# A change to a kernel

A Trainium2 kernel in Tile for eight cores. Each change is traced through the code before it is run; then its result is given, and at the end why.

## The inputs

From the reference program:

~~~python
kernel_name = 'mk_conv_preact_d2_conv_nchw256_r2_2fc7af'
~~~

The reference program's inputs, by name, type and shape, before any split over the cores:

~~~text
x: bfloat16 [4, 128, 48, 48]
L0_conv_w_offset: bfloat16 [27, 128, 3, 3]
L0_conv_b_offset: bfloat16 [27]
L0_conv_w_conv: bfloat16 [128, 128, 3, 3]
L0_conv_b_conv: bfloat16 [128]
L0_conv_gamma: bfloat16 [128]
L0_conv_beta: bfloat16 [128]
L1_conv_weight: bfloat16 [128, 128, 3, 3]
L1_conv_bias: bfloat16 [128]
~~~

## The kernel

This version passes the check below.

~~~python
import contextlib
import ml_dtypes
import numpy as np
import concourse.bass as bass
from concourse import mybir
from concourse.libnrt import PhysicalAddress, get_dma_mask_from_physical, logical_to_physical_core_id
BF = mybir.dt.bfloat16
F32 = mybir.dt.float32
ACT = mybir.ActivationFunctionType
ALU = mybir.AluOpType
ALL8 = [list(range(8))]
def input_shard_spec():
    return {"x": (("core_a", "core_b"), None, None, None)}
def V(ap, off, dims):
    return bass.AP(ap.tensor, ap.offset + off, [list(ap.ap[0])] + [list(d) for d in dims])
H = W = 48
HW = H * W
PR, PC = 30, 56
NP = 24 * 48
NF = 4
FC = NP // NF
def kernel(tc, ins, outs):
    nc = tc.nc
    x, out = ins["x"], outs[0]
    p = np.arange(128)
    pr, pc = (p % 32) // 8, p % 8
    by = np.zeros((128, 10, 10), np.float32)
    bx = np.zeros((128, 10, 16), np.float32)
    for k in range(9):
        by[:, k] = (pr + k // 3 + 2)[:, None] - np.arange(10)[None]
        bx[:, k] = (pc + k % 3 + 3)[:, None] - np.arange(16)[None]
    GRP, GRP2, SELB, SELG, ONE, EPS, CB, NCST = 260, 388, 516, 518, 526, 654, 656, 676
    NDVE, NACT = 1536, 768
    cst = np.zeros((128, NCST), np.float32)
    cst[:, :100] = by.reshape(128, 100)
    cst[:, 100:260] = bx.reshape(128, 160)
    same = (p[:, None] // 4 == p[None] // 4).astype(np.float32)
    cst[:, GRP:GRP + 128] = same * (0.25 * NDVE / HW)
    cst[:, GRP2:GRP2 + 128] = same * (0.25 / HW)
    for r in range(16):
        cst[r, SELB + r % 2] = (-1.0 if r % 2 == 0 else 1.0) / 8.0
        cst[r, SELG + 2 * (r // 4) + r % 2] = (-1.0 if r % 2 == 0 else 1.0) / 2.0
    cst[16, SELB + 1] = 1.0
    cst[16, SELG + 1 : SELG + 8 : 2] = 1.0
    cst[0, ONE:ONE + 128] = 1.0
    cst[0, EPS + 1] = 1e-5
    cst[:, CB:CB + 8] = (pr + 2)[:, None] - np.arange(8)[None]
    cst[:, CB + 8:CB + 20] = (pc + 2)[:, None] - np.arange(12)[None]
    c_f = nc.inline_tensor(cst, "cst_f32")
    far = np.zeros((128, 291), np.float32)
    gy, gx = p // 32 % 2, p // 64
    for j in range(81):
        b, k, tx = j // 27, j % 27 // 3, j % 3
        far[:, j] = 8 * b + 4 * gy + pr + k // 3 - 1
        far[:, 81 + j] = far[:, j] + 24
        far[:, 162 + j] = 16 * tx + 8 * gx + pc + k % 3 - 1
    far[:, 243:291] = np.arange(48)
    c_far = nc.inline_tensor(far, "cst_far")
    c_os = nc.inline_tensor((p[:, None] % 32 == np.arange(27)[None]).astype(ml_dtypes.bfloat16), "cst_os")
    c_id = nc.inline_tensor(np.eye(128).astype(ml_dtypes.bfloat16), "cst_id")
    c_gf = nc.inline_tensor(np.concatenate([np.eye(128), same * 0.25], 1).astype(np.float32), "cst_gf")
    with (
        tc.sbuf_pool(name="const", bufs=1) as cp,
        tc.sbuf_pool(name="work", bufs=2) as wp,
        tc.psum_pool(name="pg", bufs=3) as pgp,
        tc.psum_pool(name="ms", bufs=2) as pp,
        contextlib.ExitStack() as stack,
        tc.manual_schedule(engines={mybir.EngineType.PE, mybir.EngineType.Activation, mybir.EngineType.DVE, mybir.EngineType.Pool}),
    ):
        def ps(dt=F32):
            return pp.tile([128, 512 if dt == F32 else 1024], dt, name="ms", tag="ms")
        pid_v = nc.vector.partition_id()
        half_v, img_v = pid_v % 2, pid_v // 2
        pid_p = nc.gpsimd.partition_id()
        half_p = pid_p % 2
        xr = cp.tile([128, HW], BF, name="xr")
        xd = x[:, :, :, :].rearrange("b c h w -> (b c) (h w)")
        nc.sync.dma_start(out=xr[:, 0:1024], in_=xd[:, 0:1024])
        nc.scalar.dma_start(out=xr[:, NDVE:HW], in_=xd[:, NDVE:HW])
        nc.sync.dma_start(out=xr[:, 1024:NDVE], in_=xd[:, 1024:NDVE])
        cf = cp.tile([128, NCST], F32, name="cf")
        nc.scalar.dma_start(out=cf[:], in_=c_f[:, :])
        won = cp.tile([27, 1152], BF, name="won")
        nc.sync.dma_start(out=won[:], in_=ins["L0_conv_w_offset"][:, :, :, :].rearrange("o c a b -> o (c a b)"))
        osel = cp.tile([128, 27], BF, name="osel")
        nc.sync.dma_start(out=osel[:], in_=c_os[:, :])
        ident = cp.tile([128, 128], BF, name="ident")
        nc.sync.dma_start(out=ident[:], in_=c_id[:, :])
        boff = cp.tile([32, 1], BF, name="boff")
        nc.sync.dma_start(out=boff[0:27, :], in_=ins["L0_conv_b_offset"][:].unsqueeze(1))
        wcn = cp.tile([128, 1152], BF, name="wcn")
        nc.sync.dma_start(out=wcn[:], in_=ins["L0_conv_w_conv"][:, :, :, :].rearrange("o c a b -> o (c a b)"))
        w1n = cp.tile([128, 1152], BF, name="w1n")
        nc.sync.dma_start(out=w1n[:], in_=ins["L1_conv_weight"][:, :, :, :].rearrange("o c a b -> o (c a b)"))
        vecs = cp.tile([128, 3], BF, name="vecs")
        for i, n in enumerate(("L0_conv_gamma", "L0_conv_beta", "L1_conv_bias")):
            nc.sync.dma_start(out=vecs[:, i : i + 1], in_=ins[n][:].unsqueeze(1))
        gf = cp.tile([128, 256], F32, name="gf")
        nc.sync.dma_start(out=gf[:], in_=c_gf[:, :])
        sums = wp.tile([128, 2], F32, name="sums")
        bo = cp.tile([128, 1], F32, name="bo")
        nc.gpsimd.memset(bo[:], 0.0)
        warm = wp.tile([128, 1], F32, name="warm")
        nc.scalar.activation(warm[:], bo[:], ACT.Sigmoid)
        mhalf = cp.tile([128, 1], F32, name="mhalf")
        nc.gpsimd.memset(mhalf[:], -0.5)
        zero = cp.tile([128, 512], BF, name="zero")
        nc.gpsimd.memzero(zero[:])
        def keep_warm(n):
            t = pgp.tile([128, 1024], F32, name="pg")
            for _ in range(n):
                nc.tensor.matmul(t[:, 0:512], zero[:, 0:128], zero[:], start=True, stop=True)
        keep_warm(6)
        swb = [cp.tile([128, 2880], BF, name=f"swb{i}") for i in range(2)]
        nc.vector.memset(swb[0][:].bitcast(F32), 0.0)
        xh = cp.tile([128, PR, PC], BF, name="xh")
        nc.gpsimd.memzero(xh[:])
        woT = cp.tile([128, 9, 32], BF, name="woT")
        nc.gpsimd.memzero(woT[:])
        nc.gpsimd.memset(swb[1][:].bitcast(F32), 0.0)
        xn2 = cp.tile([128, 26 * 50], BF, name="xn2")
        nc.gpsimd.memzero(xn2[:])
        nc.gpsimd.tensor_copy(bo[0:27, :], boff[0:27, :])
        def rsqrt_chain(t, tag):
            gm = cp.tile([128, 4], F32, name="gm" + tag)
            nc.vector.tensor_copy(gm[:, 0:2], t[:, 0:2])
            nc.vector.scalar_tensor_tensor(gm[:, 2:3], gm[:, 0:1], gm[:, 0:1], gm[:, 1:2], op0=ALU.mult, op1=ALU.subtract, reverse1=True)
            nc.gpsimd.tensor_tensor(gm[:, 3:4], gm[:, 2:3], mhalf[:], op=ALU.pow)
            return gm
        t = ps()
        nc.tensor.matmul(t[:, 0:2], cf[0:1, ONE:ONE + 128], cf[0:1, EPS:EPS + 2], start=True, stop=False)
        st1 = wp.tile([128, 3, 6], F32, name="st1")
        for i in range(3):
            nc.vector.bn_stats(st1[:, i, :], xr[:, i * 512 : i * 512 + 512])
        junk = wp.tile([128, NACT], BF, name="junk")
        nc.scalar.activation(junk[:], xr[:, NDVE:HW], ACT.Identity, accum_out=sums[:, 0:1])
        nc.scalar.activation(junk[:], xr[:, NDVE:HW], ACT.Square, accum_out=sums[:, 1:2])
        pid_s = nc.scalar.partition_id()
        half_s, img_s = pid_s % 2, pid_s // 2
        mv = wp.tile([128, 2], F32, name="mv")
        nc.vector.bn_aggr(mv[:], st1[:].rearrange("p a b -> p (a b)"))
        nc.vector.scalar_tensor_tensor(mv[:, 1:2], mv[:, 0:1], mv[:, 0:1], mv[:, 1:2], op0=ALU.mult, op1=ALU.add)
        nc.tensor.matmul(t[:, 0:2], cf[:, GRP2:GRP2 + 128], sums[:], start=False, stop=False)
        nc.tensor.matmul(t[:, 0:2], cf[:, GRP:GRP + 128], mv[:], start=False, stop=True)
        tw = ps(BF)
        for k in range(9):
            nc.tensor.transpose(tw[:, k * 32 : k * 32 + 27], V(won[:], k, [[9, 128]]), ident[:27, :27])
        nc.scalar.copy(woT[:, :, 0:27], V(tw[:], 0, [[32, 9], [1, 27]]))
        gm1 = gm = rsqrt_chain(t, "1")
        nc.vector.tensor_scalar(
            xh[:, bass.ds(3 - 3 * half_v, 27), 4:52],
            xr[:, bass.ds(half_v * (21 * 48), 27 * 48)].rearrange("p (r c) -> p r c", c=48),
            gm[:, 0:1], gm[:, 3:4], ALU.subtract, ALU.mult)
        def wtrans(dst, src):
            t = pgp.tile([128, 2048], BF, name="pg")
            for k in range(9):
                nc.tensor.transpose(t[:, k * 128 : k * 128 + 128], V(src[:], k, [[9, 128]]), ident[:])
            nc.scalar.copy(dst[:].rearrange("p a b -> p (a b)"), t[:, 0:1152])
        wcT = cp.tile([128, 9, 128], BF, name="wcT")
        w1T = cp.tile([128, 9, 128], BF, name="w1T")
        wtrans(wcT, wcn)
        xl = cp.tile([128, NP], BF, name="xl")
        xe = cp.tile([128, 48], BF, name="xe")
        o_my = cp.tile([128, NP], BF, name="o_my")
        ost = cp.tile([128, 4, 6], F32, name="ost")
        edge = cp.tile([128, 96], BF, name="edge")
        edges = cp.tile([128, 8 * 96], BF, name="edges")
        smine = cp.tile([2, 128], F32, name="smine")
        smine2 = cp.tile([2, 128], F32, name="smine2")
        f_all = [cp.tile([128, 8, FC], BF, name=f"f_all{i}") for i in range(NF)]
        o4, o4s, om, a, h, hm, mk, cols, xw, xp, xT, sT, pg, po = ({} for _ in range(14))
        oms = cp.tile([128, 9 * 27], F32, name="oms")
        mk0 = cp.tile([128, 10], BF, name="mk0")
        nc.gpsimd.memset(mk0[:], 0.0)
        def off_conv(b):
            o4[b] = ps() if b == 0 else pgp.tile([128, 1024], F32, name="pg")
            for rnd in range(3):
                for j, ks in enumerate(((0, 1, 2), (3, 4), (5, 6), (7, 8))):
                    if rnd < len(ks):
                        k = ks[rnd]
                        ky, kx = k // 3, k % 3
                        nc.tensor.matmul(
                            o4[b][32 * j : 32 * j + 32, 0:384], woT[:, k, :],
                            V(xh[:], (8 * b + ky + 2) * PC + kx + 3, [[8, 6], [PC, 8], [1, 8]]),
                            start=(rnd == 0), stop=(rnd == len(ks) - 1), tile_position=(0, 32 * j))
        def off_evac(b, t0, t1):
            o4s[b, t0] = wp.tile([128, 384], BF, name="o4s")
            nc.scalar.activation(o4s[b, t0][:, 0 : (t1 - t0) * 128], o4[b][:, t0 * 128 : t1 * 128], ACT.Identity, bias=bo[:])
        def off_sum(b, t0, t1):
            om[b, t0] = ps()
            for i in range(t1 - t0):
                nc.tensor.matmul(om[b, t0][:, i * 27 : i * 27 + 27], o4s[b, t0][:, i * 128 : i * 128 + 128], osel[:], start=True, stop=True)
        def off_out(b, t0, t1):
            nc.scalar.copy(oms[:, (3 * b + t0) * 27 : (3 * b + t1) * 27], om[b, t0][:, 0 : (t1 - t0) * 27])
        def last_in():
            a[4] = wp.tile([128, 260], F32, name="a0", bufs=1)
            nc.gpsimd.tensor_tensor(V(a[4][:], 0, [[20, 5], [2, 10], [1, 2]]), V(oms[:], 216, [[4, 5], [0, 10], [2, 2]]),
                                    V(cf[:], 0, [[20, 5], [1, 10], [10, 2]]), op=ALU.add)
            nc.gpsimd.tensor_tensor(V(a[4][:], 100, [[32, 5], [2, 16], [1, 2]]), V(oms[:], 217, [[4, 5], [0, 16], [2, 2]]),
                                    V(cf[:], 100, [[32, 5], [1, 16], [16, 2]]), op=ALU.add)
        def last_abs():
            nc.scalar.activation(mk0[:, 0:9], oms[:, 234:243], ACT.Sigmoid)
            nc.scalar.activation(a[4][:], a[4][:], ACT.Abs)
        def last_hats():
            h[4] = wp.tile([128, 260], BF, name="h0", bufs=1)
            nc.vector.tensor_scalar(h[4][:], a[4][:], 1.0, 0.0, ALU.subtract, ALU.min)
        def last_mask():
            hm[4] = wp.tile([128, 100], BF, name="hm0", bufs=1)
            nc.gpsimd.tensor_tensor(V(hm[4][:], 0, [[20, 5], [2, 10], [1, 2]]), V(h[4][:], 0, [[20, 5], [2, 10], [1, 2]]),
                                    V(mk0[:], 0, [[2, 5], [0, 10], [1, 2]]), op=ALU.mult)
        def last_weights():
            sw = wp.tile([128, 1600], BF, name="sw0", bufs=1)
            nc.vector.tensor_tensor(
                V(sw[:], 0, [[320, 5], [32, 10], [2, 16], [1, 2]]),
                V(hm[4][:], 0, [[20, 5], [2, 10], [0, 16], [1, 2]]),
                V(h[4][:], 100, [[32, 5], [0, 10], [2, 16], [1, 2]]), op=ALU.mult)
            sT[4] = wp.tile([128, 800], F32, name="sT0", bufs=1)
            nc.vector.transpose(sT[4][:], sw[:].bitcast(F32))
        def pair_in(q, e, src, o):
            a[q] = wp.tile([128, 360], F32, name="a", bufs=4)
            e.tensor_tensor(V(a[q][:], 0, [[16, 9], [2, 8], [1, 2]]), V(src, o, [[2, 9], [0, 8], [27, 2]]),
                            V(cf[:], CB, [[0, 9], [1, 8], [0, 2]]), op=ALU.add)
            e.tensor_tensor(V(a[q][:], 144, [[24, 9], [2, 12], [1, 2]]), V(src, o + 1, [[2, 9], [0, 12], [27, 2]]),
                            V(cf[:], CB + 8, [[0, 9], [1, 12], [0, 2]]), op=ALU.add)
        def pair_abs(q, src, o):
            nc.scalar.activation(a[q][:], a[q][:], ACT.Abs)
            mk[q] = wp.tile([128, 18], BF, name="mk")
            nc.scalar.activation(V(mk[q][:], 0, [[2, 9], [1, 2]]), V(src, o + 18, [[1, 9], [27, 2]]), ACT.Sigmoid)
        def pair_hats(q):
            h[q] = wp.tile([128, 360], BF, name="h")
            nc.vector.tensor_scalar(h[q][:], a[q][:], 1.0, 0.0, ALU.subtract, ALU.min)
        def pair_mask(q, e):
            hm[q] = wp.tile([128, 144], BF, name="hm")
            e.tensor_tensor(V(hm[q][:], 0, [[16, 9], [2, 8], [1, 2]]), V(h[q][:], 0, [[16, 9], [2, 8], [1, 2]]),
                            V(mk[q][:], 0, [[2, 9], [0, 8], [1, 2]]), op=ALU.mult)
        def pair_weights(q):
            sw = swb[q % 2]
            for ky in range(3):
                nc.vector.tensor_tensor(
                    V(sw[:], ky * 992 + 2, [[322, 3], [32, 8], [2, 12], [1, 2]]),
                    V(hm[q][:], ky * 48, [[16, 3], [2, 8], [0, 12], [1, 2]]),
                    V(h[q][:], 144 + ky * 72, [[24, 3], [0, 8], [2, 12], [1, 2]]), op=ALU.mult)
        def pair_trans(q, kys):
            if 0 in kys:
                sT[q] = wp.tile([128, 1440], F32, name="sT")
            for ky in kys:
                r0, nr = ((0, 8), (0, 10), (2, 8))[ky]
                view = [[160, 3], [1, nr * 16]]
                nc.vector.transpose(V(sT[q][:], ky * 480 + r0 * 16, view), V(swb[q % 2][:].bitcast(F32), ky * 480 + r0 * 16, view))
        def windows(n):
            b, tx = divmod(n, 3)
            xw[n] = wp.tile([128, 640], BF, name="xw", bufs=9)
            for gx in range(2):
                nc.gpsimd.tensor_copy(
                    V(xw[n][:], gx * 64, [[128, 5], [32, 2], [16, 2], [1, 16]]),
                    V(xh[:], 8 * b * PC + 16 * tx + 8 * gx, [[2 * PC, 5], [4 * PC, 2], [PC, 2], [1, 16]]))
        def xtrans(n):
            xp[n] = ps(BF)
            for jb in range(5):
                nc.tensor.transpose(xp[n][:, jb * 128 : jb * 128 + 128], xw[n][:, jb * 128 : jb * 128 + 128], ident[:])
        def xt_evac(n, e):
            xT[n] = wp.tile([128, 5, 128], BF, name="xT", bufs=6)
            (nc.scalar.copy if e is nc.scalar else e.tensor_copy)(xT[n][:].rearrange("p a b -> p (a b)"), xp[n][:, 0:640])
        def sample(n):
            pg[n] = [pgp.tile([128, 1024], F32, name="pg") for _ in range(2)]
            sb = sT[n // 2][:].bitcast(BF)
            for jb in range(5) if n == 8 else (1, 2, 3, 0, 4):
                for g in range(4):
                    sg, o = sb[32 * g : 32 * g + 32, :], (g % 2) * 512
                    if n == 8:
                        lo, hi, mov = 0, 320, V(sg, jb * 64, [[320, 5], [1, 64]])
                    else:
                        k0, k1 = (3 if jb == 4 else 0), (6 if jb == 0 else 9)
                        lo, hi = k0 * 32, k1 * 32
                        mov = V(sg, k0 * 320 + jb * 64 + n % 2, [[320, k1 - k0], [2, 32]])
                    nc.tensor.matmul(pg[n][g // 2][:, o + lo : o + hi], xT[n][32 * g : 32 * g + 32, jb, :], mov,
                                     start=(jb == (0 if n == 8 else 1)), stop=(jb == 4), tile_position=(32 * g, 0))
        def evac(n, *engines):
            b, tx = divmod(n, 3)
            if tx == 0:
                cols[b] = wp.tile([128, 10, 384], BF, name="cols")
            for i, e in enumerate(engines):
                if n == 8:
                    dst = V(cols[b][:], tx * 128 + i * 64, [[32, 2], [768, 5], [384, 2], [1, 32]])
                    src = V(pg[n][i][:], 0, [[512, 2], [64, 5], [1, 2], [2, 32]])
                else:
                    dst = V(cols[b][:], tx * 128 + i * 64, [[32, 2], [384, 9], [1, 32]])
                    src = V(pg[n][i][:], 0, [[512, 2], [32, 9], [1, 32]])
                (nc.vector.tensor_copy if e is nc.vector else nc.scalar.copy)(dst, src)
        def conv(b, t0, t1, into=None):
            po[b, t0] = ps() if into is None else po[into]
            o = 0 if into is None else (t0 - into[1]) * 128
            for k in range(9):
                nc.tensor.matmul(po[b, t0][:, o : o + (t1 - t0) * 128], wcT[:, k, :], cols[b][:, k, t0 * 128 : t1 * 128], start=(k == 0), stop=(k == 8))
        def conv_evac(b, t0, t1):
            nc.scalar.copy(V(o_my[:], b * 384 + t0 * 16, [[8, 2 * (t1 - t0)], [48, 8], [1, 8]]),
                           V(po[b, t0][:], 0, [[64, 2 * (t1 - t0)], [8, 8], [1, 8]]))
        act, dve = nc.scalar, nc.vector
        windows(0)
        windows(1)
        off_conv(0)
        off_evac(0, 0, 2)
        off_conv(1)
        off_sum(0, 0, 2)
        off_evac(0, 2, 3)
        pair_in(0, dve, om[0, 0][:], 0)
        off_evac(1, 0, 3)
        pair_abs(0, om[0, 0][:], 0)
        off_out(0, 0, 2)
        off_sum(0, 2, 3)
        off_out(0, 2, 3)
        off_sum(1, 0, 3)
        off_out(1, 0, 3)
        windows(2)
        windows(3)
        xtrans(0)
        off_conv(2)
        xt_evac(0, dve)
        pair_hats(0)
        pair_mask(0, dve)
        pair_in(1, nc.gpsimd, oms[:], 54)
        off_evac(2, 0, 3)
        pair_weights(0)
        xtrans(1)
        xt_evac(1, act)
        pair_abs(1, oms[:], 54)
        pair_trans(0, (0, 1))
        off_sum(2, 0, 3)
        off_out(2, 0, 3)
        pair_hats(1)
        pair_mask(1, nc.gpsimd)
        pair_in(2, nc.gpsimd, oms[:], 108)
        windows(4)
        windows(5)
        pair_trans(0, (2,))
        sall = cp.tile([17, 128], F32, name="sall")
        sall2 = cp.tile([17, 128], F32, name="sall2")
        vf = cp.tile([128, 3], F32, name="vf")
        sel2 = cp.tile([17, 2], F32, name="sel2")
        reach = wp.tile([128, 1], F32, name="reach")
        top = wp.tile([1, 1], F32, name="top")
        flag = wp.tile([1, 1], mybir.dt.int32, name="flag")
        for q in range(4):
            A, B = 2 * q, 2 * q + 1
            sample(A)
            if q == 3:
                conv(1, 0, 3)
            evac(A, act, act)
            if A + 2 < 9:
                xtrans(A + 2)
            if q < 2:
                pair_abs(q + 2, oms[:], 54 * (q + 2))
            if q == 2:
                last_abs()
                conv_evac(0, 0, 3)
            if A + 2 < 9:
                xt_evac(A + 2, act)
            if q < 3:
                pair_weights(q + 1)
            sample(B)
            if B + 2 < 9:
                xtrans(B + 2)
            evac(B, act, act if q < 3 else dve)
            if q == 1:
                conv(0, 0, 3)
                nc.vector.tensor_reduce(reach[:], V(oms[:], 0, [[27, 9], [1, 18]]), axis=mybir.AxisListType.XY, op=ALU.max, apply_absolute_value=True)
            if q < 3:
                pair_trans(q + 1, (0, 1))
            if q < 2:
                pair_hats(q + 2)
                pair_mask(q + 2, nc.gpsimd)
            if q == 2:
                last_hats()
                last_mask()
            if q < 3:
                pair_trans(q + 1, (2,))
            if q == 0:
                pair_in(3, nc.gpsimd, oms[:], 162)
                windows(6)
                windows(7)
            if q == 1:
                last_in()
                windows(8)
                nc.gpsimd.memset(sall[:], 1e-5)
                nc.gpsimd.memset(sall2[:], 1e-5)
                nc.gpsimd.tensor_copy(vf[:], vecs[:])
            if B + 2 < 9:
                xt_evac(B + 2, dve)
            if q == 2:
                nc.vector.bn_stats(ost[:, 0, :], po[0, 0][:, 0:384])
                t = ps()
                nc.tensor.transpose(t[0:1, 0:128], reach[:], gf[:, 0:128])
                nc.vector.tensor_reduce(top[:], t[0:1, 0:128], axis=mybir.AxisListType.X, op=ALU.max)
                nc.vector.tensor_scalar(flag[:], top[:], 2.0, None, ALU.is_gt)
                nc.gpsimd.tensor_copy(xl[:], xr[:, bass.ds(half_p * NP, NP)])
                nc.gpsimd.tensor_copy(xe[:], xr[:, bass.ds(NP - half_p * 48, 48)])
                cc = stack.enter_context(tc.collective(replica_groups=ALL8, shared_outs=[edges[:], sall[0:16, :], sall2[0:16, :]] + [f[:] for f in f_all], sems=7))
                last_weights()
                nc.vector.tensor_copy(sel2[:], cf[0:17, bass.ds(img_v * 2 + SELG, 2)])
        sample(8)
        far_off = nc.values_load(flag[:], min_val=0, max_val=1)
        conv_evac(1, 0, 3)
        conv(2, 0, 2)
        evac(8, dve, act)
        nc.vector.bn_stats(ost[:, 1, :], po[1, 0][:, 0:384])
        nc.vector.bn_stats(ost[:, 2, :], po[2, 0][:, 0:256])
        conv(2, 2, 3)
        conv_evac(2, 0, 2)
        nc.vector.bn_stats(ost[:, 3, :], po[2, 2][:, 0:128])
        conv_evac(2, 2, 3)
        with tc.If(far_off > 0):
            with (
                tc.sbuf_pool(name="far", bufs=1) as fp,
                tc.sbuf_pool(name="far2", bufs=2) as fp2,
            ):
                ft = fp.tile([128, 291], F32, name="ft")
                nc.sync.dma_start(out=ft[:], in_=c_far[:, :])
                xf = fp.tile([128, HW], BF, name="xf")
                nc.vector.tensor_scalar(xf[:], xr[:], gm1[:, 0:1], gm1[:, 3:4], ALU.subtract, ALU.mult)
                xfT = fp.tile([128, 18, 128], BF, name="xfT")
                for i in range(18):
                    t = ps(BF)
                    nc.tensor.transpose(t[:, 0:128], xf[:, i * 128 : i * 128 + 128], ident[:])
                    nc.vector.tensor_copy(xfT[:, i, :], t[:, 0:128])
                pos = fp.tile([128, 3, 81], F32, name="pos")
                def picked(o, step):
                    return V(oms[:], o, [[81, 3], [step, 9], [27, 3]])
                base = fp.tile([128, 81], F32, name="base")
                nc.vector.tensor_copy(base[:], ft[:, bass.ds(half_v * 81, 81)])
                shape = [[27, 3], [3, 9], [1, 3]]
                nc.vector.tensor_tensor(V(pos[:], 0, shape), picked(0, 2), V(base[:], 0, shape), op=ALU.add)
                nc.vector.tensor_tensor(V(pos[:], 81, shape), picked(1, 2), V(ft[:], 162, shape), op=ALU.add)
                nc.scalar.activation(V(pos[:], 162, shape), picked(18, 1), ACT.Sigmoid)
                fcols = fp.tile([128, 81 * 128], BF, name="fcols")
                with tc.For_i(0, 81) as j:
                    ah = fp2.tile([128, 96], F32, name="ah")
                    nc.vector.tensor_scalar(ah[:, 0:48], ft[:, 243:291], pos[:, 0, bass.ds(j, 1)], None, ALU.subtract)
                    nc.vector.tensor_scalar(ah[:, 48:96], ft[:, 243:291], pos[:, 1, bass.ds(j, 1)], None, ALU.subtract)
                    nc.scalar.activation(ah[:], ah[:], ACT.Abs)
                    hh = fp2.tile([128, 96], BF, name="hh")
                    nc.scalar.activation(hh[:], ah[:], ACT.Relu, bias=1.0, scale=-1.0)
                    nc.vector.tensor_scalar(hh[:, 0:48], hh[:, 0:48], pos[:, 2, bass.ds(j, 1)], None, ALU.mult)
                    fw = fp2.tile([128, HW], BF, name="fw")
                    nc.vector.tensor_tensor(fw[:].rearrange("p (r c) -> p r c", c=48), V(hh[:], 0, [[1, 48], [0, 48]]),
                                            V(hh[:], 48, [[0, 48], [1, 48]]), op=ALU.mult)
                    fwT = fp2.tile([128, 18, 128], BF, name="fwT")
                    for u, v in ((0, 8), (8, 16), (16, 18)):
                        t = ps(BF)
                        for i in range(u, v):
                            nc.tensor.transpose(t[:, (i - u) * 128 : (i - u) * 128 + 128], fw[:, i * 128 : i * 128 + 128], ident[:])
                        nc.vector.tensor_copy(fwT[:, u:v, :], V(t[:], 0, [[128, v - u], [1, 128]]))
                    t = ps()
                    for i in range(18):
                        nc.tensor.matmul(t[:, 0:128], xfT[:, i, :], fwT[:, i, :], start=(i == 0), stop=(i == 17))
                    nc.vector.tensor_copy(fcols[:, bass.ds(j * 128, 128)], t[:, 0:128])
                for b in range(3):
                    t = ps()
                    for k in range(9):
                        nc.tensor.matmul(t[:, 0:384], wcT[:, k, :], fcols[:, (b * 9 + k) * 384 : (b * 9 + k) * 384 + 384], start=(k == 0), stop=(k == 8))
                    nc.vector.tensor_copy(V(o_my[:], b * 384, [[8, 6], [48, 8], [1, 8]]), V(t[:], 0, [[64, 6], [8, 8], [1, 8]]))
                for i, (u, v) in enumerate(((0, 384), (384, 768), (768, 1024), (1024, 1152))):
                    nc.vector.bn_stats(ost[:, i, :], o_my[:, u:v])
        nc.gpsimd.tensor_copy(V(edge[:], 0, [[48, 2], [1, 48]]), V(o_my[:], 0, [[23 * 48, 2], [1, 48]]))
        omv = wp.tile([128, 2], F32, name="omv")
        nc.vector.bn_aggr(omv[:], ost[:].rearrange("p a b -> p (a b)"))
        nc.vector.scalar_tensor_tensor(omv[:, 1:2], omv[:, 0:1], omv[:, 0:1], omv[:, 1:2], op0=ALU.mult, op1=ALU.add)
        t = ps()
        nc.tensor.transpose(t[0:2, 0:128], omv[:], gf[:, 0:128])
        nc.vector.tensor_copy(smine[:], t[0:2, 0:128])
        i0 = cc.remote_dma_broadcast_einops(sall[0:16, :], smine[:], remote_sem=cc.sems[0], repeat="R p f -> S (R p) f")
        i1 = cc.remote_dma_broadcast_einops(edges[:].rearrange("p (r f) -> p r f", r=8), edge[:], remote_sem=cc.sems[1], repeat="R p f -> S p R f")
        wtrans(w1T, w1n)
        cc.wait_inc(cc.sems[0], i0, acquire=[sall[:]])
        cc.wait_inc(cc.sems[1], i1, acquire=[edges[:]])
        t = ps()
        nc.tensor.matmul(t[:, 0:2], sall[:], cf[0:17, SELB:SELB + 2], start=True, stop=True)
        keep_warm(10)
        gm = rsqrt_chain(t, "b")
        ab = wp.tile([128, 2], F32, name="ab")
        nc.vector.tensor_tensor(ab[:, 0:1], gm[:, 3:4], vf[:, 0:1], op=ALU.mult)
        nc.vector.scalar_tensor_tensor(ab[:, 1:2], gm[:, 0:1], ab[:, 0:1], vf[:, 1:2], op0=ALU.mult, op1=ALU.add)
        y1 = cp.tile([128, NP], BF, name="y1")
        x1 = cp.tile([128, NP], BF, name="x1")
        st2 = wp.tile([128, 3, 6], F32, name="st2")
        for i in range(3):
            s = slice(i * 384, i * 384 + 384)
            if i == 0:
                nc.vector.tensor_scalar(y1[:, s], o_my[:, s], ab[:, 0:1], ab[:, 1:2], ALU.mult, ALU.add)
                nc.vector.scalar_tensor_tensor(x1[:, s], y1[:, s], 0.0, xl[:, s], op0=ALU.max, op1=ALU.add)
            else:
                nc.scalar.activation(y1[:, s], o_my[:, s], ACT.Relu, bias=ab[:, 1:2], scale=ab[:, 0:1])
                nc.vector.tensor_tensor(x1[:, s], y1[:, s], xl[:, s], op=ALU.add)
            nc.vector.bn_stats(st2[:, i, :], x1[:, s])
        mv = wp.tile([128, 2], F32, name="mv2")
        nc.vector.bn_aggr(mv[:], st2[:].rearrange("p a b -> p (a b)"))
        nc.vector.scalar_tensor_tensor(mv[:, 1:2], mv[:, 0:1], mv[:, 0:1], mv[:, 1:2], op0=ALU.mult, op1=ALU.add)
        t = ps()
        nc.tensor.matmul(t[0:2, 0:128], mv[:], gf[:, 128:256], start=True, stop=True)
        keep_warm(3)
        nc.vector.tensor_copy(smine2[:], t[0:2, 0:128])
        i0 = cc.remote_dma_broadcast_einops(sall2[0:16, :], smine2[:], remote_sem=cc.sems[2], repeat="R p f -> S (R p) f")
        cc.wait_inc(cc.sems[2], i0, acquire=[sall2[:]])
        ye = wp.tile([128, 48], BF, name="ye")
        nc.scalar.activation(ye[:], edges[:, bass.ds(img_s * 192 + 96 - half_s * 48, 48)], ACT.Relu, bias=ab[:, 1:2], scale=ab[:, 0:1])
        nc.gpsimd.tensor_tensor(ye[:], ye[:], xe[:], op=ALU.add)
        t = ps()
        nc.tensor.matmul(t[:, 0:2], sall2[:], sel2[:], start=True, stop=True)
        keep_warm(6)
        gm = rsqrt_chain(t, "2")
        nc.vector.tensor_scalar(V(xn2[:], 51, [[50, 24], [1, 48]]), V(x1[:], 0, [[48, 24], [1, 48]]), gm[:, 0:1], gm[:, 3:4], ALU.add, ALU.mult)
        nc.vector.tensor_scalar(xn2[:, bass.ds(25 * 50 + 1 - half_v * 1250, 48)], ye[:], gm[:, 0:1], gm[:, 3:4], ALU.add, ALU.mult)
        for i in range(NF):
            t = ps()
            for k in range(9):
                ky, kx = k // 3, k % 3
                nc.tensor.matmul(t[:, 0:FC], w1T[:, k, :], V(xn2[:], (i * (24 // NF) + ky) * 50 + kx, [[50, 24 // NF], [1, 48]]),
                                 start=(k == 0), stop=(k == 8))
            nc.vector.scalar_tensor_tensor(f_all[i][:, 0, :], t[:, 0:FC], vf[:, 2:3], x1[:, i * FC : i * FC + FC], op0=ALU.add, op1=ALU.add)
        od = out[:, :, :, :].rearrange("b c h w -> c b (h w)").rearrange("c b (s i f) -> c b s i f", s=2, i=NF)
        for arm in tc.SwitchCoreId([mybir.EngineType.Pool, mybir.EngineType.SP, mybir.EngineType.Activation]):
            rank = arm.logical % 8
            chip = [logical_to_physical_core_id(arm.logical - rank + r, arm.node_id_4, trn_type="TRN2") for r in range(8)]
            masks = [get_dma_mask_from_physical(c, chip[0]) for c in chip]
            for i in range(NF):
                if rank == 0:
                    cc.wait_inc(cc.sems[3 + i], sum(m.bit_count() for m in masks[1:]), acquire=[f_all[i][:]])
                    for s in range(2):
                        (nc.scalar if s else nc.sync).dma_start(
                            out=od[:, :, s, i, :], in_=f_all[i][:].rearrange("p (b s) f -> p b s f", b=4)[:, :, s, :])
                else:
                    to = PhysicalAddress.from_phys(chip[0], node_id=arm.node_id_4)
                    cc.remote_dma(f_all[i][:, rank, :], f_all[i][:, 0, :], remote_sem=cc.sems[3 + i],
                                  pid=to.pnc, routing_id=to.rid, dma_engine_mask=masks[rank])
~~~

## The check

Each version is built for the chip and then run in the instruction-level simulator with its race detector on. The run must end, and the outputs must be finite and agree with the reference within bounds. A version can fail by a data race, a semaphore race, a deadlock, NaN or inf, wrong values, a read of memory that it has not written, or a refusal by the build. The simulator fills memory that was never written with NaN and refuses most reads of bytes that still belong to an earlier tile. Tile gives a tile its slot at its first write; tiles of one tag take their slots in the order in which the code first writes them, while other ready work may be reordered; a deadlock over slots is found when the kernel is built.

## Change 1, to the kernel above

~~~diff
--- before.py
+++ after.py
@@ -159,6 +159,7 @@
         wcT = cp.tile([128, 9, 128], BF, name="wcT")
         w1T = cp.tile([128, 9, 128], BF, name="w1T")
         wtrans(wcT, wcn)
+        keep_warm(3)
         xl = cp.tile([128, NP], BF, name="xl")
         xe = cp.tile([128, 48], BF, name="xe")
         o_my = cp.tile([128, NP], BF, name="o_my")
@@ -187,7 +188,7 @@
             o4s[b, t0] = wp.tile([128, 384], BF, name="o4s")
             nc.scalar.activation(o4s[b, t0][:, 0 : (t1 - t0) * 128], o4[b][:, t0 * 128 : t1 * 128], ACT.Identity, bias=bo[:])
         def off_sum(b, t0, t1):
-            om[b, t0] = ps()
+            om[b, t0] = pgp.tile([128, 1024], F32, name="pg") if (b, t0) == (0, 0) else ps()
             for i in range(t1 - t0):
                 nc.tensor.matmul(om[b, t0][:, i * 27 : i * 27 + 27], o4s[b, t0][:, i * 128 : i * 128 + 128], osel[:], start=True, stop=True)
         def off_out(b, t0, t1):
@@ -309,29 +310,33 @@
         off_out(0, 0, 2)
         off_sum(0, 2, 3)
         off_out(0, 2, 3)
+        xtrans(0)
         off_sum(1, 0, 3)
         off_out(1, 0, 3)
         windows(2)
         windows(3)
-        xtrans(0)
         off_conv(2)
+        keep_warm(2)
         xt_evac(0, dve)
         pair_hats(0)
         pair_mask(0, dve)
         pair_in(1, nc.gpsimd, oms[:], 54)
+        pair_in(2, nc.gpsimd, oms[:], 108)
         off_evac(2, 0, 3)
         pair_weights(0)
         xtrans(1)
-        xt_evac(1, act)
         pair_abs(1, oms[:], 54)
         pair_trans(0, (0, 1))
         off_sum(2, 0, 3)
+        keep_warm(3)
         off_out(2, 0, 3)
+        xt_evac(1, act)
+        pair_abs(2, oms[:], 108)
         pair_hats(1)
         pair_mask(1, nc.gpsimd)
-        pair_in(2, nc.gpsimd, oms[:], 108)
         windows(4)
         windows(5)
+        pair_in(3, nc.gpsimd, oms[:], 162)
         pair_trans(0, (2,))
         sall = cp.tile([17, 128], F32, name="sall")
         sall2 = cp.tile([17, 128], F32, name="sall2")
@@ -345,25 +350,27 @@
             sample(A)
             if q == 3:
                 conv(1, 0, 3)
-            evac(A, act, act)
-            if A + 2 < 9:
-                xtrans(A + 2)
-            if q < 2:
-                pair_abs(q + 2, oms[:], 54 * (q + 2))
+            if q == 1:
+                pair_abs(3, oms[:], 162)
             if q == 2:
                 last_abs()
-                conv_evac(0, 0, 3)
-            if A + 2 < 9:
+            evac(A, act, act)
+            if q < 3:
+                xtrans(A + 2)
                 xt_evac(A + 2, act)
-            if q < 3:
                 pair_weights(q + 1)
             sample(B)
-            if B + 2 < 9:
+            if q < 3:
                 xtrans(B + 2)
+            if q == 2:
+                xtrans(8)
             evac(B, act, act if q < 3 else dve)
             if q == 1:
                 conv(0, 0, 3)
                 nc.vector.tensor_reduce(reach[:], V(oms[:], 0, [[27, 9], [1, 18]]), axis=mybir.AxisListType.XY, op=ALU.max, apply_absolute_value=True)
+            if q == 2:
+                conv_evac(0, 0, 3)
+                xt_evac(8, act)
             if q < 3:
                 pair_trans(q + 1, (0, 1))
             if q < 2:
@@ -374,19 +381,18 @@
                 last_mask()
             if q < 3:
                 pair_trans(q + 1, (2,))
+                xt_evac(B + 2, dve)
             if q == 0:
-                pair_in(3, nc.gpsimd, oms[:], 162)
                 windows(6)
                 windows(7)
+                last_in()
             if q == 1:
-                last_in()
                 windows(8)
                 nc.gpsimd.memset(sall[:], 1e-5)
                 nc.gpsimd.memset(sall2[:], 1e-5)
                 nc.gpsimd.tensor_copy(vf[:], vecs[:])
-            if B + 2 < 9:
-                xt_evac(B + 2, dve)
             if q == 2:
+                last_weights()
                 nc.vector.bn_stats(ost[:, 0, :], po[0, 0][:, 0:384])
                 t = ps()
                 nc.tensor.transpose(t[0:1, 0:128], reach[:], gf[:, 0:128])
@@ -395,7 +401,6 @@
                 nc.gpsimd.tensor_copy(xl[:], xr[:, bass.ds(half_p * NP, NP)])
                 nc.gpsimd.tensor_copy(xe[:], xr[:, bass.ds(NP - half_p * 48, 48)])
                 cc = stack.enter_context(tc.collective(replica_groups=ALL8, shared_outs=[edges[:], sall[0:16, :], sall2[0:16, :]] + [f[:] for f in f_all], sems=7))
-                last_weights()
                 nc.vector.tensor_copy(sel2[:], cf[0:17, bass.ds(img_v * 2 + SELG, 2)])
         sample(8)
         far_off = nc.values_load(flag[:], min_val=0, max_val=1)
~~~

### Trace

1. The hunks in order.
 - `keep_warm(3)` after `wtrans(wcT, wcn)`: one more `pg` tile.
 - `off_sum`: `om[0,0]` moves from tag `ms` (2 slots) to `pg` (3 slots).
 - `xtrans(0)` moves before `off_sum(1, 0, 3)`. `keep_warm(2)` and `keep_warm(3)` are added. `pair_in(2)`, `pair_abs(2)`, `pair_in(3)` move up and `xt_evac(1, act)` moves down (tags `a`, `mk`, `xT`, `ms`).
 - Loop: `pair_abs(3)` at q=1 and `last_abs()` go before `evac(A)`. `xtrans(8)` moves from q=3 to q=2, right after `xtrans(7)`. `conv_evac(0, 0, 3)` and `xt_evac(8, act)` follow `evac(B)` (tags `ms`, `xT`).
 - Loop end: `xt_evac(B + 2, dve)` follows `pair_trans(q + 1, (2,))`, `last_in()` moves to q=0, and `last_weights()` goes before the `bn_stats`.

2. PSUM space: `pg` is 3 tiles of 4096 bytes (6 banks) and `ms` is 2 tiles of 2048 bytes (2 banks), so all 8 banks are used, as before. `om[0,0]` as `[128, 1024]` F32 has the tag's size; its columns 0..53 lie in the first bank. DVE and ScalarE read it, which the Trainium skill's PSUM page allows both engines.

3. `pg` before the loop. Code order is keep_warm(6), wtrans, keep_warm(3), o4[1], om[0,0], o4[2], keep_warm(2), keep_warm(3). Does o4[2] lack a slot? o4[1] is freed by `off_evac(1, 0, 3)`. om[0,0] is freed by `pair_in(0, dve, ...)`, `pair_abs(0, ...)` and `off_out(0, 0, 2)`, all earlier in code than `off_conv(2)`. The warm tiles have only PE writers. Every holder's reader precedes the next demand for its slot, so this closes.

4. `mk`, `a`, `h`, `hm`. `a` has 4 slots for a[0]..a[3], so the early `pair_in(3)` fits with nothing freed. `mk` has 2: mk[2] in `pair_abs(2)` needs mk[0], freed by `pair_mask(0, dve)`, which is earlier. mk[3] at q=1 needs mk[1], freed by `pair_mask(1, nc.gpsimd)` before the loop. h[2] and hm[2] at q=0 need h[0] and hm[0], last read by `pair_weights(0)`. All close.

5. Data of the moved reads. `pair_in(2)` reads oms from 108 to 152. `off_out(1, 0, 3)` writes 81 to 161 and stands before it. `pair_in(3)` reads 162 to 206 and `last_in()` 216 to 235; `off_out(2, 0, 3)` writes 162 to 242 and stands before both. `pair_abs(2)` reads oms[126..] and a[2], both written. `last_abs()` reads a[4], written at q=0, before q=2. `last_weights()` still follows `last_hats()` and `last_mask()`, and precedes `sample(8)`. `xtrans(8)` reads xw[8], written by `windows(8)` at q=1. Nothing is read unwritten.

6. `ms` up to q=0. Order: t, tw, o4[0], om[0,2], xp[0], om[1,0], xp[1], om[2,0]. xp[0] takes o4[0]'s slot, freed by `off_evac(0, 2, 3)`. om[1,0] takes om[0,2]'s, freed by `off_out(0, 2, 3)`. xp[1] and om[2,0] take the slots freed by `off_out(1, 0, 3)` and `xt_evac(0, dve)`. Then `off_out(2, 0, 3)` and `xt_evac(1, act)` free both. No problem in this stretch.

7. `ms` in the loop, first and middle trips.
 - q=0: xp[2] is freed by `xt_evac(2, act)`, xp[3] by `xt_evac(3, dve)`.
 - q=1: xp[4] is freed by `xt_evac(4, act)`. xp[5] takes the other slot. `conv(0, 0, 3)` writes po[0,0] in xp[4]'s old slot. `xt_evac(5, dve)` frees xp[5].
 At the end of q=1 one slot is held by po[0,0], whose readers `conv_evac(0, 0, 3)` and `nc.vector.bn_stats(ost[:, 0, :], po[0, 0][:, 0:384])` are both in q=2.

8. `ms` at q=2. xp[6] takes the free slot, and `xt_evac(6, act)` frees it. After `sample(5)`, `xtrans(B + 2)` gives xp[7] that slot. Next on PE is `xtrans(8)`. Is a slot free for xp[8]? The two holders are xp[7] and po[0,0]. xp[7] is freed by `xt_evac(7, dve)`. po[0,0] needs `conv_evac` on Activation and also the `bn_stats` on DVE, which stands after `xt_evac(B + 2, dve)` in DVE's program order, kept by `tc.manual_schedule`. So in either case xp[8] waits for `xt_evac(7, dve)`.

9. Can `xt_evac(7, dve)` run before xp[8]? On DVE it follows pair_weights(3), pair_trans(3, (0, 1)), last_hats, pair_trans(3, (2,)). These depend on last_abs (before `evac(4)` on Activation) and on sT[1]'s readers, sample(2) and sample(3); none needs xtrans(8). By engine order alone it could run.

10. Its destination is tag `xT`, `bufs=6`. In code order `xt_evac(8, act)` stands in the `if q == 2:` block before the `if q < 3:` block holding `xt_evac(B + 2, dve)`. So the first writes of the tag come in order xT[0]..xT[6], xT[8], xT[7]. The capacity is ample, since xT[0]..xT[5] are read by samples already issued. But tiles of one tag are first written in the order in which the code writes them, so xT[7]'s first write has to come after xT[8]'s.

11. Following that round: xT[8]'s write is the copy of xp[8], so it needs `xtrans(8)`. `xtrans(8)` needs an `ms` slot, so it needs `xt_evac(7, dve)` (step 8). `xt_evac(7, dve)` is xT[7]'s first write, so it comes after xT[8]'s. The cycle closes over the two tags. It does not depend on timing: both `ms` slots are necessarily held there.

12. Does the passing version have it? There xp[8] was written at q=3, after `xt_evac(7, dve)`, and xT went in order 0..8. The inversion of 7 and 8 is new, and only at q=2; at q=0 and q=1 the Activation copy of the even tile precedes both the odd transpose and its copy.

13. Remaining places. `pg` in the loop: each `sample` takes 2 of 3 slots, released by `evac` of the previous one, whose order against `sample` is unchanged. `cols[2]` takes cols[0]'s slot after `conv(0, 0, 3)`. `last_in()` at q=0 is the sole user of tag `a0`. Nothing else stands out.

14. Weighing: accesses, shapes and engines are legal, and no unordered pair appears. The one fault is the slot cycle xp[8] – xT[8] – xT[7] – xp[7], met on every schedule while slots are assigned, so before any simulation. It rests on the first-write order of the tag `xT`; engine order alone would let DVE go on. The forecast is a deadlock found at build.

Verdict before the run: it deadlocks (chance of passing: 14 in 100).

### Result

The version deadlocked.

~~~text
concourse.bass_interp.DeadlockException: Deadlock detected!
Tile ms_612 (needed by I-613, InstMatmult from kernel.py::261) is waiting for a slot of tag 'ms' (without tag= or offset=, a tile's tag is its name) of pool 'ms' (bufs=2); all of that tag's slots are held by ms_520, ms_606.
If the tiles on a line above must be live at the same time, raise bufs= for their tag or give some of them another tag.
Core 0, ins I-614, InstMatmult from kernel.py::261 deadlocked waiting for instruction I-613, InstMatmult from kernel.py::261 to start in instruction I-614
Core 0, ins I-615, InstMatmult from kernel.py::261 deadlocked waiting for instruction I-614, InstMatmult from kernel.py::261 to start in instruction I-615
Core 0, ins I-617, InstMatmult from kernel.py::261 deadlocked waiting for instruction I-616, InstMatmult from kernels/tile_own_e
~~~

## Trying a fix

Step 11 already found this fault. `ms_612` is xp[8]; the holders `ms_520` and `ms_606` are po[0,0] and xp[7]. `xt_evac(8, act)` stands before `xt_evac(B + 2, dve)` at q=2, so only the first-write order in `xT` needs restoring; the early `xtrans(8)` can stay.

~~~diff
--- before.py
+++ after.py
@@ -371,5 +371,4 @@
             if q == 2:
                 conv_evac(0, 0, 3)
-                xt_evac(8, act)
             if q < 3:
                 pair_trans(q + 1, (0, 1))
@@ -383,4 +382,6 @@
                 pair_trans(q + 1, (2,))
                 xt_evac(B + 2, dve)
+                if q == 2:
+                    xt_evac(8, act)
             if q == 0:
                 windows(6)
~~~

The first writes of `xT` now run 0 to 8. The copy of xp[7] needs neither xp[8] nor xT[8], so it frees a slot for `xtrans(8)`. Activation keeps its order, since none of its instructions lies between the two places. The following `t = ps()` can take the slot of po[0,0] or xp[8], both with reachable readers. The remaining risk is a second fault elsewhere in the large change, hidden by the build error; the recount of `pg`, `a` and `mk` shows none. Chance of passing: 87 in 100.

The patched version passed the check.

The run confirms that moving one line is enough: with `xT[7]` written before `xT[8]`, the kernel builds and passes; it was not run on a chip. This cures the fault and keeps the early `xtrans(8)`. It gives up nothing that the change could have had: `xp[8]` waits for DVE's copy of `xp[7]` wherever `xt_evac(8, act)` stands, since that copy also comes before the `bn_stats` that frees `po[0,0]`. No other place needs mending. The change's other hunks passed together and are not proven singly.

## Why change 1 failed

The rule that decides the case is the check's: tiles of one tag are first written in the order in which the code writes them. The shown message names only the `ms` tag, so the `xT` link came from the code, and the run bears it out, since the patch moves nothing else.

On a chip. The build stops while the instructions are being ordered, so no program exists and nothing reaches a chip.

The trace in hindsight. The forecast before the first run was right, and by the real cause. Steps 8 to 11 decided it, and they hold. The patched version supports them: it changes the first-write order of `xT` and leaves both `ms` holders as they were.

Step 9 speaks of engine order alone, and there it is right; the first-write order of `xT`, added in step 10, is what holds DVE's copy back. Step 12 names correctly what protected the passing kernel. The clean findings of steps 3 to 5 and 13 were not tested by a build that stopped, but the patched version keeps those lines and passes.

To carry over. When the first write of a tile is moved earlier, list the holders of every slot of its tag at that point. At least one holder must have all its remaining uses free to run before the moved write. Engine order, data dependences and the first-write order of the tags those uses write can each put such a use behind the moved write; if every holder has a use placed so, the slots deadlock.
